# Transformer block with softmax and hierarchical attention, feed-forward and routed experts

A Trainium2 kernel in raw Bass, and a series of changes to it. Each change is traced through the code, then its result is given.

The kernel pushes four batches through a layer as a software pipeline: a first section, a loop of three turns over a body section, and a last section. `batches` emits this frame for each engine from its parts `rest`, `junction` and `head`, where `rest` and `junction` carry one batch on while the next is prepared, and `head` takes the next batch with the first one's experts beside it. `product_plan` gives every tensor-engine product a place in PSUM, and the semaphores `filled` and `drained` count each place's signalled products and its uses; the tensor engine asserts that its products follow the plan. Other hand-offs use named semaphores, whose awaited counts `Batch` computes from the section, the loop register and the number of batches ahead. In the second attention of `rest`, the vector engine also runs `stats0` and `norm0`, which prepare the following batch's `xn`.

## The inputs

The reference program's inputs, by name, type and shape:

~~~text
L0_attn_x: float32 [4, 512, 128]
L0_attn_Wq: float32 [128, 128]
L0_attn_Wk: float32 [128, 128]
L0_attn_Wv: float32 [128, 128]
L0_attn_Wo: float32 [128, 128]
L0_attn_bo: float32 [128]
L0_ffn_w_gate: int32 [384, 128]
L0_ffn_w_up: int32 [384, 128]
L0_ffn_w_down: int32 [128, 384]
L1_attn_w_qkv: float32 [3072, 128]
L1_attn_w_out: float32 [128, 1024]
L1_attn_b_out: float32 [128]
L1_ffn_g1: float32 [128]
L1_ffn_g2: float32 [128]
L1_ffn_w_down: float32 [128, 64]
L1_ffn_wq: float32 [64, 64]
L1_ffn_wk: float32 [64, 64]
L1_ffn_wv: float32 [64, 64]
L1_ffn_w_up: float32 [64, 128]
L1_ffn_router_w: float32 [128, 8]
L1_ffn_w1: float32 [8, 128, 256]
L1_ffn_w2: float32 [8, 256, 128]
L1_ffn_w3: float32 [8, 128, 256]
~~~

## The kernel

This version passes the check below. Parts that the changes do not touch are left out, as marked.

~~~python
from contextlib import ExitStack
import concourse.bass as bass
from concourse import mybir
import numpy as np
F32 = mybir.dt.float32
BF16 = mybir.dt.bfloat16
I32 = mybir.dt.int32
U32 = mybir.dt.uint32
ALU = mybir.AluOpType
ACT = mybir.ActivationFunctionType
AX = mybir.AxisListType
P = 128
BATCH, N, D = 4, 512, 128
T = N // P
H = 16
HD0, HD1, HDH = 8, 4, 64
HIDDEN = 384
FC0 = HIDDEN // P
EXPERTS, F = 8, 256
FC1 = F // P
BLOCK = 16
LEVELS = 4
LN_EPS, RMS_EPS, H_EPS = 1e-5, 1e-5, 1e-8
W_SCALE = 1.0 / 127.0
NEG = -1e30
R, C = 2, H // 2
G, GH = 4, 4
SLOT = 64
MROW = 48
Q_PARTS = (0, 1, 2, 0, 1, 0)
K_PARTS = (0, 0, 0, 1, 1, 2)
XT = T + 2
UNITS = G * XT // 2
SOFT = GH * T
P_RING = 6
L0_AT = 5
OT_AT = 6
MT_AT = 3
LAG = 3
MAXIMA = G * SOFT
MAX_FROM = 4
MAX1_FROM = 3
BANK, PLACES = 4, 12
def sharing(place):
    return [BANK + 2 * place, BANK + 2 * place + 1] if place < BANK else [(place - BANK) // 2]
SMAX_BANKS, MT_BANK = ((0, 1, 2), (2, 3)), 3
ST_BANKS, O_T_BANKS, O_BANKS = ((0, 1, 2, 3), (0, 1, 2)), ((4, 5), (3, 5)), ((6, 7), (6, 6))
SPREAD_BANK, HOUT_BANK = 7, 4
NORM0_AT = 34
ENDINGS = {1: ("asum",)}
for _t in range(T):
    ENDINGS.update({6 + 6 * _t: ("spread", _t, 0), 8 + 6 * _t: ("spread", _t, 1), 11 + 6 * _t: ("hout", _t)})
def pieces_at(u):
    g = u // 3 + 1
    if g >= G:
        return []
    return projections(g)[4 * (u % 3):4 * (u % 3 + 1)]
def projections(g):
    return [("hqk", g, cc, side, ext) for cc in range(2) for side in range(2) for ext in range(2)] + \
        [("hv", g, tp) for tp in range(XT // 2)]
def in_turn(pieces, steps):
    order = []
    for k in range(max(len(pieces), len(steps))):
        order += [("piece", p) for p in pieces[k:k + 1]] + [("step", n) for n in steps[k:k + 1]]
    return order
def maxima_at(u):
    if u < MAX1_FROM:
        return [], []
    lo, hi = [(u + k - MAX1_FROM) * MAXIMA // (UNITS - MAX1_FROM) for k in range(2)]
    return list(range(lo, (lo + hi) // 2)), list(range((lo + hi) // 2, hi))
def beside_places():
    def hidden(e, fc):
        return [("hidden", e, fc, k) for k in range(2)]
    def output(e, tiles=range(T)):
        return [("output", e, t) for t in tiles]
# ... lines 76 to 92 left out
BESIDE = beside_places()
EXPERT_ORDER = [item for items in BESIDE.values() for item in items]
def product_plan():
    plans = {}
    state = {}
    def begin(section):
        state.update(plan={}, uses=[0] * PLACES, signals=[0] * PLACES, order=[])
        plans[section] = (state["plan"], state["uses"], state["signals"])
    def use(place, *key, signalled=True):
        order = state["order"]
        since = order[len(order) - order[::-1].index(place):] if place in order else order
        shared = {o: state["uses"][o] for o in sharing(place) if o in since or place not in order}
        state["uses"][place] += 1
        state["signals"][place] += signalled
        order.append(place)
        state["plan"][key] = (place, state["uses"][place], state["signals"][place], shared)
    def expert(kind, e, *piece):
        if kind == "hidden" and piece[1] == 0:
            use(1 + piece[0] if e < MAX_FROM else 2, "ehid", e, piece[0])
        if kind == "output" and piece[0] == 0:
            use(BANK + 6 + e % 2, "ey", e)
    def beside(on, place):
        for item in BESIDE.get(place, []) if on else []:
            expert(*item)
    def maxima(a, n):
        g, i = divmod(n, SOFT)
        use(BANK + SMAX_BANKS[a][n % len(SMAX_BANKS[a])], "smax", a, g, i)
        if g and i == MT_AT:
            use(BANK + MT_BANK, "mT", a, g - 1)
        if n == MAXIMA - 1:
            use(BANK + MT_BANK, "mT", a, G - 1)
    def attention(a):
        for n in range(MAXIMA + LAG):
            g, i = divmod(n, SOFT)
            if g < G:
                use(BANK + ST_BANKS[a][n % len(ST_BANKS[a])], "st", a, g, i)
            if i == LAG and g < G:
                use(BANK + O_T_BANKS[a][g % 2], "oT", a, g, signalled=False)
            if g and i == OT_AT:
                use(BANK + O_BANKS[a][(g - 1) % 2], "o", a, g - 1)
            if a == 1 and n in ENDINGS:
                ending(*ENDINGS[n])
        use(BANK + O_BANKS[a][(G - 1) % 2], "o", a, G - 1)
    def ending(kind, *piece):
        if kind != "hout":
            use(BANK + SPREAD_BANK, kind, *piece)
        elif piece[0] == 0:
            use(BANK + HOUT_BANK, "hout")
    def junction(b, n):
        if n:
            use(BANK + 2, "xnT")
        if b:
            use(BANK + O_BANKS[1][0], "aoT", 1)
        if n:
            use(0, "rope", 0)
        if b:
            use(BANK + 4, "up1")
        if n:
            use(BANK + 3, "v0")
            use(3, "rope", 1)
        if b:
            use(BANK + 5, "tT")
            use(BANK + 4, "logit")
    def head(on):
        beside(on, "start")
        beside(on, "gate")
        for f in range(FC0):
            use((0, 3)[f % 2], "ffn", f)
        beside(on, "ffn")
        for n in range(MAXIMA):
            maxima(0, n)
            beside(on, ("max", n))
        attention(0)
        use(BANK + O_BANKS[0][0], "aoT", 0)
        use(BANK + 0, "out0")
        beside(on, "out0")
        beside(on, "norm1")
        use(BANK + 1, "xn1T")
        beside(on, "xn1T")
        beside(on, "square")
        use(BANK + 3, "hT")
        beside(on, "hT")
        use(BANK + 0, "c")
        use(1, "rope", 2)
        use(BANK + 1, "v1")
    def rest():
        for key in projections(0):
            use(3, *key)
        for u in range(UNITS + 2):
            if u < UNITS:
                use(0, "hs", u)
                early, late = maxima_at(u)
                for n in early:
                    maxima(1, n)
            if u >= 2 and (u - 2) % 3 == 0:
                use(2, "hy", (u - 2) // 3, signalled=False)
            if u < UNITS:
                for kind, key in in_turn(pieces_at(u), late):
                    if kind == "piece":
                        use(3, *key)
                    else:
                        maxima(1, key)
        attention(1)
    begin("first")
    junction(False, True)
    head(False)
    begin("body")
    rest()
    junction(True, True)
    head(True)
    begin("last")
    rest()
    junction(True, False)
    for item in EXPERT_ORDER:
        expert(*item)
    return plans
PLANS = product_plan()
class Batch:
    def __init__(self, section, reg, ahead):
        self.section, self.reg, self.ahead = section, reg, ahead
    def count(self, per_batch, k):
        k += per_batch * self.ahead
        return k if self.section != "body" else self.reg * per_batch + k
    def plan_count(self, kind, place, k):
        first, body = PLANS["first"][kind][place], PLANS["body"][kind][place]
        if self.section == "first":
            return k
        if self.section == "last":
            return first + (BATCH - 1) * body + k
        return self.reg * body + (first + k)
RINGS = {"hqk", "hv"}
def ring_before(plan):
    reader = {"hqk": "act", "hv": "act"}
    last, found = {}, {}
    for key, (pair, *_) in plan.items():
        before = last.get(pair)
        found[key] = before is not None and reader.get(key[0], 0) == reader.get(before[0], 1)
        last[pair] = key
    return found
LAST_KIND = {section: ring_before(plan[0]) for section, plan in PLANS.items()}
def build(nc, dram, out):
    ctx = ExitStack()
    with ctx:
        def sb(name, shape, dt=F32):
            return ctx.enter_context(nc.sbuf_tensor(name, shape, dt))
        psum = ctx.enter_context(nc.psum_tensor("psum", [P, 8, N], F32))
        primed = []
        def sem(name, per_batch=0, prime=False):
            s = ctx.enter_context(nc.semaphore(name))
            if prime:
                primed.append(s)
            return s, per_batch, int(prime)
        w = {name: sb("w_" + name, shape) for name, shape in RESIDENT.items()}
        w_f = {name: sb("f_" + name, [P, HIDDEN]) for name in ("gate", "up", "down")}
        zeros = sb("zeros", [P, N], BF16)
# ... lines 248 to 304 left out
        filled = [sem(f"filled_{i}", prime=True) for i in range(PLACES)]
        drained = [sem(f"drained_{i}", prime=True) for i in range(PLACES)]
        setup_pool = sem("setup_pool")
        setup_dve = sem("setup_dve")
# ... lines 309 to 332 left out
        silu_done = sem("silu_done", FC0)
        esilu_done = sem("esilu_done", EXPERTS * FC1)
        base_done = sem("base_done", 1)
        coarse_done = sem("coarse_done", COARSE_STEPS)
        hmax_done = sem("hmax_done", UNITS)
        hsub_done = sem("hsub_done", UNITS)
        hexp_done = sem("hexp_done", UNITS)
        hsum_done = sem("hsum_done", UNITS)
        habd_done = sem("habd_done", UNITS)
        hpv_done = sem("hpv_done", UNITS, prime=True)
        arc_done = sem("arc_done", 1)
        wide_rc = sem("wide_rc", T)
        acc_done = sem("acc_done", 1)
        route_done = sem("route_done", ROUTE_STEPS)
        route_exp = sem("route_exp", 1)
        def nth(s, b, k):
            assert k + s[2] > 0
            return s[0], b.count(s[1], k + s[2])
        def fill(b, *key):
            place, _, signal, _ = PLANS[b.section][0][key]
            return filled[place][0], b.plan_count(2, place, signal + 1)
        def drain(b, *key):
            place, use, _, _ = PLANS[b.section][0][key]
            return drained[place][0], b.plan_count(1, place, use + 1)
        def room(b, *key):
            place, use, _, shared = PLANS[b.section][0][key]
            held = 2 if key[0] in RINGS and use > 1 and LAST_KIND[b.section][key] else 1
            return [(place, use - held)] + list(shared.items())
        def ends(b, *key):
            return filled[PLANS[b.section][0][key][0]][0], 1
        def frees(b, *key):
            return drained[PLANS[b.section][0][key][0]][0], 1
        def bank(b, *key):
            place, use, _, _ = PLANS[b.section][0][key]
            if place >= BANK:
                return place - BANK
            return 2 * place + (use % 2 if key[0] in RINGS else 0)
        def batches(engine, rest, junction, head, last):
            junction(None, Batch("first", 0, 0))
            head(Batch("first", 0, 0), None)
            copy = engine.alloc_register("turn")
            with engine.Fori(0, BATCH - 1) as reg:
                b, after = Batch("body", reg, 0), Batch("body", reg, 1)
                rest(b, after)
                engine.reg_mov(copy, reg)
                again = engine.snap(copy)
                b, after = Batch("body", again, 0), Batch("body", again, 1)
                junction(b, after)
                head(after, b)
            b = Batch("last", 0, BATCH - 1)
            rest(b, None)
            junction(b, None)
            last(b)
        def beside(moe, place, do):
            for item in BESIDE.get(place, []) if moe else []:
                do(moe, *item)
        def apart(dve, at):
            dve.memset(scratch[:, at:at + 1], 0.0)
        block = ctx.enter_context(nc.Block())
        @block.sync
        def _(sp):
            x_v = dram["x"].rearrange("b (t p) d -> b p t d", p=P)
            out_v = out.rearrange("b (t p) d -> b p t d", p=P)
            def stack(b, a):
                hd = (HD0, HD1)[a]
                rows = hd * C
                for r in range(R):
                    to = qs[SLOT * r + MROW:SLOT * r + MROW + 2, C * r:C * (r + 1), :]
                    sp.dma_start(to, zeros[0:2 * C, :]).then_inc(stack_in[a][0], 16)
                    if a == 1:
                        used = 6 * HD1
                        for p0 in range(used, MROW, 16):
                            n = min(16, MROW - p0)
                            sp.dma_start(ks[SLOT * r + p0:SLOT * r + p0 + n, :, :], zeros[0:n * C, :])\
                                .then_inc(stack_in[a][0], 16)
                for side, (dst, order) in enumerate(((qs, Q_PARTS), (ks, K_PARTS))):
                    sp.wait_ge(*nth(lo_done, b, side + 1 if a == 0 else 3))
                    for s, part in enumerate(order):
                        for r in range(R):
                            p0 = SLOT * r + hd * s
                            if side == 0:
                                to = qs[p0:p0 + hd, C * r:C * (r + 1), :]
                            else:
                                to = ks[p0:p0 + hd, :, :]
                            src = parts[rows * r:rows * (r + 1), side, part, :] if a == 0 else \
                                parts[64 * side + rows * r:64 * side + rows * (r + 1), 0, part, :]
                            sp.dma_start(to, src).then_inc(stack_in[a][0], 16)
            def maxima_rows(b, a, g):
# ... lines 421 to 436 left out
            def store(b, last_expert):
                sp.wait_ge(*last_expert)
                sp.dma_start(out_v[bass.ds(b.count(1, 0), 1), :, :, :].rearrange("a p t d -> (a p) t d"),
                             x1[:, :, :]).then_inc(out_done[0], 16)
            def head(b, moe):
                stacks(b, 0)
                rows(b, 0)
                if moe:
                    store(moe, drain(moe, "ey", EXPERTS - 1))
                stacks(b, 1)
            def rest(b, after):
                if after:
                    sp.wait_ge(*nth(base_done, b, 1))
                    load_x(after)
                rows(b, 1)
            load_x(Batch("first", 0, 0))
            sp.wait_ge(setup_dve[0], SETUP_DVE)
            sp.wait_ge(setup_pool[0], SETUP_POOL)
            batches(sp, rest, lambda b, after: None, head, lambda b: store(b, drain(b, "ey", EXPERTS - 1)))
            sp.wait_ge(out_done[0], 16 * BATCH + out_done[2])
        @block.gpsimd
        def _(pool):
# ... lines 459 to 475 left out
            def norm0(b):
# ... lines 477 to 479 left out
                pool.tensor_tensor(x_sb[:, :, :], x_sb[:, :, :],
                                   w["bo"][:, :].unsqueeze(1).to_broadcast([P, T, D]), ALU.add)\
                    .then_inc(xb_done[0], 1)
            def head(b, moe):
                pool.wait_ge(*nth(stats1_done, b, 2 * T))
                inverse_root(b, 1, rstd_done, 0, mv[1][:, :, 1], 0)
                pool.wait_ge(*nth(ss_done, b, T))
                inverse_root(b, 1, rstd_done, 1, rms[:, :], 1)
                pool.wait_ge(*drain(b, "xn1T"))
                pool.wait_ge(*nth(hpv_done, b, 0))
                src, at, width = xn1T[:, :], 0, N // 2
                for level in range(1, LEVELS + 1):
                    pair = src.rearrange("p (n two) -> p n two", two=2)
                    if level > 1:
                        pool.wait_ge(*nth(coarse_done, b, level - 1))
                    pool.tensor_tensor(sums[:, at:at + width], pair[:, :, 0], pair[:, :, 1], ALU.add)\
                        .then_inc(coarse_done[0], 1)
                    src, at, width = sums[:, at:at + width], at + width, width // 2
                pool.wait_ge(*nth(coarse_done, b, LEVELS))
                at, to = 0, 0
                for level in range(1, LEVELS + 1):
                    width = N >> level
                    halves = sums[:, at:at + width].rearrange("p (k two i) -> p k two i", two=2, i=BLOCK)
                    half = width // 2
                    for kind, (odd, power) in enumerate(((1, level), (0, level), (0, 0))):
                        scale = w["halves"][:, power:power + 1].unsqueeze(2)\
                            .to_broadcast([P, half // BLOCK, BLOCK])
                        pool.tensor_tensor(
                            coarse[:, kind, to:to + half].rearrange("p (k i) -> p k i", i=BLOCK),
                            halves[:, :, odd, :], scale, ALU.mult).then_inc(coarse_done[0], 1)
                    at, to = at + width, to + half
            def rest(b, after):
                pool.wait_ge(*nth(xn1_done, b, T))
                pool.wait_ge(*nth(out_done, b, 0))
                pool.tensor_tensor(x1[:, :, :], x_sb[:, :, :],
                                   w["b_out"][:, :].unsqueeze(1).to_broadcast([P, T, D]), ALU.add)\
                    .then_inc(base_done[0], 1)
                for u in range(UNITS):
                    pool.wait_ge(*nth(hmax_done, b, u + 1))
                    pool.tensor_tensor(s32[:, u % 2, :, :], s32[:, u % 2, :, :],
                                       hmx[:, u % 2, :].unsqueeze(2).to_broadcast([P, 2 * GH, 32]),
                                       ALU.subtract).then_inc(hsub_done[0], 1)
                if after:
                    norm0(after)
            def junction(b, after):
                if not b:
                    norm0(after)
                    return
                pool.wait_ge(*nth(ss_done, b, 2 * T))
                inverse_root(b, 1, rstd_done, 2, rms[:, :], 1)
                pool.wait_ge(*drain(b, "up1"))
                pool.wait_ge(*drain(b, "hout"))
                pool.tensor_tensor(x1[:, :, :], x1[:, :, :], x2[:, :, :], ALU.add).then_inc(acc_done[0], 1)
# ... lines 533 to 539 left out
        def _(act):
# ... lines 541 to 557 left out
            def attention(b, a):
                for g in range(G):
                    for i in range(SOFT):
                        n = (a * G + g) * SOFT + i
                        width = N - (i % T) * P
                        act.wait_ge(*fill(b, "st", a, g, i))
                        act.wait_ge(*nth(pv_done, b, max(n - P_RING + 1, 0)))
                        act.activation(probs[:, n % P_RING, 0:width], psum[:, bank(b, "st", a, g, i), 0:width],
                                       ACT.Exp, scale=(1.0 / HD0, 1.0 / HD1 ** 0.5)[a])\
                            .then_inc(*frees(b, "st", a, g, i))
                        if i == LAG and g:
                            output(b, a, g - 1)
                output(b, a, G - 1)
# ... lines 571 to 573 left out
            def output(b, a, g):
# ... lines 575 to 577 left out
                act.activation(o_sb[:, :], psum[:, bank(b, "oT", a, g), :], ACT.Copy).then_inc(*frees(b, "oT", a, g))
            def expert(b, kind, e, *piece):
                if kind == "output" or piece[1] == 0:
                    return
# ... lines 582 to 587 left out
                act.activation(esilu[fc], psum[:, bank(b, "ehid", e, fc), :], ACT.Silu)\
                    .then_inc(esilu_done[0], 1)
            def junction(b, after):
                if after:
                    act.wait_ge(*fill(after, "xnT"))
                    act.activation(xnT[:, :], psum[:, bank(after, "xnT"), :], ACT.Copy)\
                        .then_inc(*frees(after, "xnT"))
                if b:
                    take_ao(b, 1)
                if after:
                    act.wait_ge(*fill(after, "v0"))
                    act.activation(v_aug[:, :, :, 0:HD0],
                                   psum[:, bank(after, "v0"), :].rearrange("p (t h d) -> p t h d", t=T, h=H),
                                   ACT.Copy).then_inc(*frees(after, "v0"))
                    split(after, 0, rot[:, 0, :], 0)
                if b:
                    act.wait_ge(*fill(b, "tT"))
                    act.activation(hT[:, :], psum[:, bank(b, "tT"), :], ACT.Copy, scale=w["g2"][:, 0:1])\
                        .then_inc(*frees(b, "tT"))
                if after:
                    split_rest(after, 0, rot[:, 0, :], 0)
                    split(after, 1, rot[:, 2, :], 1)
                    split_rest(after, 1, rot[:, 2, :], 1)
                if b:
                    act.wait_ge(*nth(route_done, b, ROUTE_SUB))
                    act.activation(route[:, 1, :, :], route[:, 0, :, :], ACT.Exp).then_inc(route_exp[0], 1)
            def head(b, moe):
                beside(moe, "start", expert)
                beside(moe, "gate", expert)
# ... lines 617 to 643 left out
                act.activation(v_aug[:, :, :, 0:HD1],
                               psum[:, bank(b, "v1"), 0:T * 64].rearrange("p (t h d) -> p t h d", t=T, h=H),
                               ACT.Copy).then_inc(*frees(b, "v1"))
            def rest(b, after):
                def take(key):
                    g = key[1]
# ... lines 650 to 680 left out
            def last(b):
                for item in EXPERT_ORDER:
                    expert(b, *item)
# ... lines 684 to 736 left out
        def _(dve):
# ... lines 738 to 819 left out
            def maxima_step(b, a, n):
                g, i = divmod(n, SOFT)
                row_maxima(b, a, g, i)
                if g and i == MT_AT:
                    negate_maxima(b, a, g - 1)
                if n == MAXIMA - 1:
                    negate_maxima(b, a, G - 1)
            def attention(b, a, after):
                for n in range(MAXIMA):
                    g, i = divmod(n, SOFT)
                    if g and i == OT_AT:
                        normalise(b, a, g - 1)
                    if after and n == NORM0_AT:
                        stats0(after)
                    if after and n == NORM0_AT + 8:
                        norm0(after)
                    if a == 1 and n in ENDINGS:
                        ending(b, *ENDINGS[n])
                normalise(b, a, G - 1)
            def widen(b, t):
                dve.tensor_copy(rc_wide[:, t % 2, :, :],
                                a_rc[:, 1, t, :].unsqueeze(2).to_broadcast([P, H, HDH]))\
                    .then_inc(wide_rc[0], 1)
            def ending(b, kind, *piece):
                if kind == "asum":
                    dve.wait_ge(*fill(b, "asum"))
                    dve.tensor_scalar(a_rc[:, 0, :, :], psum[:, bank(b, "asum"), 0:T * H].rearrange(
# ... lines 847 to 851 left out
                    widen(b, 1)
                elif kind == "spread":
                    t, half = piece
                    y = wide[:, 4 * half:4 * half + 4, t * P:(t + 1) * P]
# ... lines 856 to 862 left out
                elif piece[0] == T - 1:
                    dve.wait_ge(*nth(base_done, b, 1))
                    dve.wait_ge(*fill(b, "hout"))
                    dve.tensor_tensor(x1[:, :, :], psum[:, bank(b, "hout"), :].rearrange("p (t d) -> p t d", t=T),
                                      x1[:, :, :], ALU.add).then_inc(*frees(b, "hout"))
            def expert(b, kind, e, *piece):
                if kind == "output":
                    if piece[0] == T - 1:
                        add_expert(dve, b, e)
# ... lines 872 to 876 left out
                dve.tensor_tensor(wide[:, 2 * (e % 2) + fc, :], psum[:, bank(b, "ehid", e, fc) + 1, :],
                                  esilu[fc], ALU.mult).then_inc(*frees(b, "ehid", e, fc))
            def junction(b, after):
                if not b:
                    stats0(after)
                    norm0(after)
                if b:
                    dve.wait_ge(*fill(b, "up1"))
                    dve.tensor_tensor(x2[:, :, :], psum[:, bank(b, "up1"), :].rearrange("p (t d) -> p t d", t=T),
                                      xn1[:, :, :], ALU.add).then_inc(*frees(b, "up1"))
                    dve.wait_ge(*drain(b, "up1"))
                    square_sums(b, 1, x2)
                if after:
                    rotate(after, 0, 0, "rope0", 0)
                if b:
                    rms_norm(b, 3, x2)
                if after:
                    rotate(after, 1, 2, "rope0", 1)
                    split(after, 0, 0, 0)
                    split(after, 1, 2, 1)
                if b:
                    router_start(dve, b)
            def head(b, moe):
                beside(moe, "start", expert)
                if moe:
# ... lines 902 to 931 left out
            def rest(b, after):
                def extract(u):
                    kind = 0 if u % 3 < 2 else 1
                    pair = psum[:, bank(b, "hs", u):bank(b, "hs", u) + 2, :].rearrange("p k (h n) -> p (k h) n", n=P)
                    dve.wait_ge(*fill(b, "hs", u))
                    if u >= 2:
                        dve.wait_ge(*nth(hexp_done, b, u - 1))
                    for q in range(4):
                        rows = slice(32 * q, 32 * q + 32)
                        ins = dve.tensor_tensor(
                            s32[rows, u % 2, :, :], pair[rows, :, rows],
                            w["band"][rows, kind, :].unsqueeze(1).to_broadcast([32, 2 * GH, 32]), ALU.add)
                    ins.then_inc(*frees(b, "hs", u))
                    dve.wait_ge(*drain(b, "hs", u))
                    dve.tensor_reduce(hmx[:, u % 2, :], s32[:, u % 2, :, :], AX.X, ALU.max)\
                        .then_inc(hmax_done[0], 1)
                def turn(u):
                    g, tp = u // 3, u % 3
                    dve.wait_ge(*nth(hexp_done, b, u + 1))
                    dve.tensor_reduce(
                        a_sum[:, 2 * tp:2 * tp + 2, GH * g:GH * (g + 1)].rearrange("p t (c r) -> p r t c", r=R),
                        a32[:, u % 2, :, :].rearrange("p (r t c) n -> p r t c n", r=R, t=2), AX.X, ALU.add)\
                        .then_inc(hsum_done[0], 1)
                    if u >= 2:
                        dve.wait_ge(*nth(hpv_done, b, u - 1))
                    for q in range(4):
                        rows = slice(32 * q, 32 * q + 32)
                        ins = dve.transpose(a_bd[rows, u % 2, :, rows], a32[rows, u % 2, :, :])
                    ins.then_inc(habd_done[0], 1)
                for u in range(UNITS + 1):
                    early, late = maxima_at(u) if u < UNITS else ([], [])
                    for n in early:
                        maxima_step(b, 1, n)
                    if u < UNITS:
                        extract(u)
                    if u:
                        turn(u - 1)
                    for n in late:
                        maxima_step(b, 1, n)
                attention(b, 1, after)
            def last(b):
                for n, item in enumerate(EXPERT_ORDER):
                    if n == len(BESIDE["start"]):
                        router_end(dve, b)
                    expert(b, *item)
            batches(dve, rest, junction, head, last)
        @block.tensor
        def _(pe):
            ident = w["ident"][:, :]
            used = {"first": [], "body": [], "last": []}
            seen = {}
            def product(b, *key):
                used[b.section].append(key)
                for place, n in room(b, *key):
                    if n > seen.get((b.section, place), -1):
                        pe.wait_ge(drained[place][0], b.plan_count(1, place, n + 1))
                        seen[b.section, place] = n
                return bank(b, *key)
            def turn4(b, key, src, ready, n0, parts_of=P):
                k = product(b, *key)
                for t in range(T):
                    if ready is not None:
                        pe.wait_ge(*nth(ready, b, n0 + t + 1))
                    ins = pe.transpose(psum[0:parts_of, k, t * P:(t + 1) * P], src[:, t, 0:parts_of], ident)
                ins.then_inc(*ends(b, *key))
            def scores_q(b, a, g, i):
                r, cc, t = i // (SOFT // R), i // T % (GH // R), i % T
                c = g * GH // R + cc
                k = product(b, "smax", a, g, i)
                pe.matmul(psum[:, k, 0:(t + 1) * P], qs[:, C * r + c, t * P:(t + 1) * P],
                          ks[:, c, 0:(t + 1) * P], start=True, stop=True)
                pe.matmul(psum[:, k, t * P:(t + 1) * P], ident_b[:, :], hidden[:, 0, :], start=False, stop=True,
                          skip_group_check=True).then_inc(*ends(b, "smax", a, g, i))
            def turn_maxima(b, a, g):
                k = product(b, "mT", a, g)
                pe.wait_ge(*drain(b, "smax", a, g, SOFT - 1))
                pe.transpose(psum[0:SOFT, k, 0:P], maxima[:, g % 2, :], ident).then_inc(*ends(b, "mT", a, g))
            def scores_k(b, a, g, i):
                j, kb = i // T, i % T
                h = g * GH + j
                k = product(b, "st", a, g, i)
                if i == 0:
                    pe.wait_ge(*nth(m_in[g], b, 16 * M_DMAS * (a + 1)))
                pe.matmul(psum[:, k, 0:N - kb * P], ks[:, h // R, kb * P:(kb + 1) * P],
# ... lines 1016 to 1026 left out
            def turn_output(b, a, g):
# ... lines 1028 to 1031 left out
                ins.then_inc(*ends(b, "o", a, g))
            def ending(b, kind, *piece):
                if kind == "asum":
                    k = product(b, "asum")
                    pe.wait_ge(*nth(hsum_done, b, UNITS))
                    for t in range(T):
                        to = psum[:, k, t * H:(t + 1) * H]
# ... lines 1039 to 1042 left out
                    ins.then_inc(*ends(b, "asum"))
                elif kind == "spread":
                    t, half = piece
                    k = product(b, "spread", t, half)
# ... lines 1047 to 1051 left out
                    ins.then_inc(*ends(b, "spread", t, half))
                else:
                    t = piece[0]
                    k = bank(b, "hout")
# ... lines 1056 to 1064 left out
            def maxima_step(b, a, n):
                g, i = divmod(n, SOFT)
                if n == 0:
                    pe.wait_ge(*nth(stack_in[a], b, 16 * STACK_DMAS[a]))
                scores_q(b, a, g, i)
                if g and i == MT_AT:
                    turn_maxima(b, a, g - 1)
                if n == MAXIMA - 1:
                    turn_maxima(b, a, G - 1)
            def attention(b, a):
                for n in range(MAXIMA + LAG):
                    g, i = divmod(n, SOFT)
                    if g < G:
                        scores_k(b, a, g, i)
                    if i == LAG and g < G:
                        product(b, "oT", a, g)
                    if n >= LAG:
                        weigh(b, a, *divmod(n - LAG, SOFT))
                    if g and i == OT_AT:
                        turn_output(b, a, g - 1)
                    if a == 1 and n in ENDINGS:
                        ending(b, *ENDINGS[n])
                turn_output(b, a, G - 1)
            def turn_ao(b, a):
# ... lines 1089 to 1092 left out
                ins.then_inc(*ends(b, "aoT", a))
            def expert(b, kind, e, *piece):
                if kind == "hidden":
                    fc, i = piece
                    k = bank(b, "ehid", e, fc)
# ... lines 1098 to 1106 left out
                if t == 0:
                    product(b, "ey", e)
                    for fc in range(FC1 if e < MAX_FROM else 1):
                        pe.wait_ge(*drain(b, "ehid", e, FC1 - 1 - fc))
                for fc in range(FC1):
# ... lines 1112 to 1120 left out
            def rope(b, k):
# ... lines 1122 to 1125 left out
                ins.then_inc(*ends(b, "rope", k))
            def junction(b, after):
                if after:
                    turn4(after, ("xnT",), xn, xn_done, 0)
# ... lines 1130 to 1148 left out
                if b:
# ... lines 1150 to 1155 left out
                    ins.then_inc(*ends(b, "logit"))
            def head(b, moe):
                beside(moe, "start", expert)
                beside(moe, "gate", expert)
# ... lines 1160 to 1204 left out
            def rest(b, after):
                def project(key):
                    k = product(b, *key)
                    g = key[1]
                    if key[0] == "hqk":
                        _, _, cc, side, ext = key
                        lhs = w["qkv"][:, side * H * HDH + (2 * g + cc) * P:][:, 0:P]
                        if g == 0 and ext == 1:
                            pe.wait_ge(*nth(coarse_done, b, COARSE_STEPS))
                        rhs, n = (xn1T[:, :], N) if ext == 0 else (coarse[:, side, :], 2 * P)
                        pe.matmul(psum[:, k, 0:n], lhs, rhs, start=True, stop=True).then_inc(*ends(b, *key))
                        return
                    for i in range(2):
                        t = 2 * key[2] + i
                        lhs = xn1T[:, t * P:(t + 1) * P] if t < T else \
                            coarse[:, 2, (t - T) * P:(t - T + 1) * P]
                        ins = pe.matmul(psum[:, k, i * GH * HDH:(i + 1) * GH * HDH], lhs,
                                        w["qkv"][:, 2 * H * HDH + g * GH * HDH:][:, 0:GH * HDH],
                                        start=True, stop=True)
                    ins.then_inc(*ends(b, *key))
                def hscores(u, steps):
                    g, tp = u // 3, u % 3
                    k = product(b, "hs", u)
                    if tp == 0:
                        pe.wait_ge(*drain(b, "hqk", g, 1, 1, 1))
                    for i in range(2):
                        t = 2 * tp + i
                        for j in range(GH):
                            rows = slice(64 * (j % 2), 64 * (j % 2) + 64)
                            m = 2 * i + j // 2
                            for n in steps[:1] if GH * i + j else []:
                                maxima_step(b, 1, n)
                            del steps[:1 if GH * i + j else 0]
                            ins = pe.matmul(psum[:, k + j % 2, m * P:(m + 1) * P],
                                            qT[g % 2][rows, j // 2, t * P:(t + 1) * P],
                                            kT[g % 2][rows, j // 2, t * P:(t + 1) * P], start=True, stop=True)
                    ins.then_inc(*ends(b, "hs", u))
                    assert not steps
                def hweigh(u):
# ... lines 1244 to 1249 left out
                    for i in range(2):
                        t = 2 * tp + i
                        for j in range(GH):
                            rows = slice(64 * (j % 2), 64 * (j % 2) + 64)
                            y = psum[rows, k + j // 2, :]
                            v = v_h[:, g % 2, t, j * HDH:(j + 1) * HDH]
                            at = 0
                            for level in (range(0, 1) if t < T else range(1, 2) if t == T
                                          else range(2, LEVELS + 1)):
                                if level == 0:
                                    to, n = y[:, t * P:(t + 1) * P], P
                                    rhs = a_bd[:, u % 2, (j % 2) * GH + 2 * i + j // 2, :]
                                else:
                                    span = 2 * BLOCK << level
                                    n = N // span * BLOCK
                                    to = y.rearrange("p (k s) -> p k s", s=span)[
                                        :, :, span // 2 + (1 << level) - 1:span:1 << level]
                                    rhs = a_bd[:, u % 2, (j % 2) * GH + 2 * i + j // 2, at:at + n]\
                                        .rearrange("p (k i) -> p k i", i=BLOCK)
                                    at += n
                                ins = pe.matmul(to, v, rhs, start=(t == 0), stop=(level == LEVELS),
                                                skip_group_check=True)
                    ins.then_inc(hpv_done[0], 1)
                for key in projections(0):
                    project(key)
                for u in range(UNITS + 2):
                    if u < UNITS:
                        early, late = maxima_at(u)
                        hscores(u, early)
                    if u >= 2:
                        hweigh(u - 2)
                    if u < UNITS:
                        for kind, key in in_turn(pieces_at(u), late):
                            if kind == "piece":
                                project(key)
                            else:
                                maxima_step(b, 1, key)
                attention(b, 1)
            def last(b):
                for item in EXPERT_ORDER:
                    expert(b, *item)
            batches(pe, rest, junction, head, last)
            for section, keys in used.items():
                plan = list(PLANS[section][0])
                assert keys == plan, [(section, u, k) for u, k in zip(keys, plan) if u != k][:3]
M_DMAS = 2 * R
STACK_DMAS = (2 * 6 * R + R, 2 * 6 * R + R + 2 * R)
COARSE_STEPS = LEVELS * 4
ROUTE_SUB = T + 1
ROUTE_STEPS = 2 * T + 12
SETUP_DVE = 2 + R + 4
SETUP_POOL = 7
RESIDENT = {
    "qk0": [P, 4, P], "v0": [P, P], "o0": [P, P], "rope0": [P, 2, N], "ident": [P, P],
    "bo": [P, P], "neg_half": [P, T], "eps": [P, 2, T], "halves": [P, LEVELS + 1],
    "qkv": [P, 3 * H * HDH], "out": [P, 8, P], "b_out": [P, P], "g1": [P, 1], "g2": [P, 1],
    "down1": [P, 64], "qk1": [64, 2, P], "v1": [64, 64], "up1": [64, P], "router": [P, EXPERTS],
    "w1": [P, EXPERTS, F], "w3": [P, EXPERTS, F], "w2": [P, EXPERTS * FC1, P],
    "rope1": [P, 2, N], "band": [P, 2, 32], "scatter": [P, 2, N], "numbers": [P, EXPERTS],
}
FIRST = ["qk0", "ident", "v0", "gate", "up", "rope0", "o0", "down", "bo", "neg_half", "eps"]
REST = [k for k in RESIDENT if k not in FIRST]
# ... lines 1312 to 1320 left out
def constants():
# ... lines 1322 to 1326 left out
    c["halves"] = np.tile((0.5 ** np.arange(LEVELS + 1)).astype(np.float32), (P, 1))
# ... lines 1328 to 1332 left out
    for level in range(1, LEVELS + 1):
        i = 0 if level == 1 else 1
        span = 2 * BLOCK << level
        for k in range(N // span):
# ... lines 1337 to 1340 left out
    c["numbers"] = np.tile(np.arange(EXPERTS, dtype=np.float32), (P, 1))
    return c
def swapped(order):
    return order ^ 1
def kernel(**inputs):
    import concourse.bacc as bacc
    from concourse.bass_utils import run_bass_kernel_spmd
    a = {k: np.asarray(v) for k, v in inputs.items()}
    o0, o1 = head_order(HD0), head_order(HD1)
    def chunks(m):
# ... lines 1351 to 1372 left out
    for name, v in arrays.items():
        v = np.ascontiguousarray(v)
        sent[f"in_{name}"] = v
        dram[name] = nc.dram_tensor(f"in_{name}", v.shape, mybir.dt.from_np(v.dtype), kind="ExternalInput").ap()
    out = nc.dram_tensor("out", (BATCH, N, D), F32, kind="ExternalOutput").ap()
# ... lines 1378 to 1380 left out
~~~

## The check

Each version is built for the chip and then run in the instruction-level simulator with its race detector on. The run must end, and the outputs must be finite and agree with the reference within bounds. A version can fail by a data race (a PSUM bank conflict among them), a semaphore race, a deadlock, NaN or inf, wrong values, a read of memory that it has not written, or a refusal by the build. The simulator fills memory that was never written with NaN and refuses most reads of bytes that still belong to an earlier tile.

## Change 1, to the kernel above

~~~diff
--- before.py
+++ after.py
@@ -181,13 +181,13 @@
         for u in range(UNITS + 2):
             if u < UNITS:
                 use(0, "hs", u)
-                early, late = maxima_at(u)
-                for n in early:
+                before, after = maxima_at(u)
+                for n in before:
                     maxima(1, n)
             if u >= 2 and (u - 2) % 3 == 0:
                 use(2, "hy", (u - 2) // 3, signalled=False)
             if u < UNITS:
-                for kind, key in in_turn(pieces_at(u), late):
+                for kind, key in in_turn(pieces_at(u), after):
                     if kind == "piece":
                         use(3, *key)
                     else:
@@ -357,7 +357,8 @@
         def room(b, *key):
             place, use, _, shared = PLANS[b.section][0][key]
             held = 2 if key[0] in RINGS and use > 1 and LAST_KIND[b.section][key] else 1
-            return [(place, use - held)] + list(shared.items())
+            return [(drained[place][0], b.plan_count(1, place, use - held + 1))] + \
+                [(drained[o][0], b.plan_count(1, o, n + 1)) for o, n in shared.items()]
         def ends(b, *key):
             return filled[PLANS[b.section][0][key][0]][0], 1
         def frees(b, *key):
@@ -370,15 +371,11 @@
         def batches(engine, rest, junction, head, last):
             junction(None, Batch("first", 0, 0))
             head(Batch("first", 0, 0), None)
-            copy = engine.alloc_register("turn")
             with engine.Fori(0, BATCH - 1) as reg:
-                b, after = Batch("body", reg, 0), Batch("body", reg, 1)
-                rest(b, after)
-                engine.reg_mov(copy, reg)
-                again = engine.snap(copy)
-                b, after = Batch("body", again, 0), Batch("body", again, 1)
-                junction(b, after)
-                head(after, b)
+                for part in (rest, junction, lambda b, after: head(after, b)):
+                    engine.get_value_cache().barrier()
+                    own = reg
+                    part(Batch("body", own, 0), Batch("body", own, 1))
             b = Batch("last", 0, BATCH - 1)
             rest(b, None)
             junction(b, None)
@@ -979,13 +976,10 @@
         def _(pe):
             ident = w["ident"][:, :]
             used = {"first": [], "body": [], "last": []}
-            seen = {}
             def product(b, *key):
                 used[b.section].append(key)
-                for place, n in room(b, *key):
-                    if n > seen.get((b.section, place), -1):
-                        pe.wait_ge(drained[place][0], b.plan_count(1, place, n + 1))
-                        seen[b.section, place] = n
+                for free in room(b, *key):
+                    pe.wait_ge(*free)
                 return bank(b, *key)
             def turn4(b, key, src, ready, n0, parts_of=P):
                 k = product(b, *key)
@@ -1274,12 +1268,12 @@
                     project(key)
                 for u in range(UNITS + 2):
                     if u < UNITS:
-                        early, late = maxima_at(u)
-                        hscores(u, early)
+                        before, after = maxima_at(u)
+                        hscores(u, before)
                     if u >= 2:
                         hweigh(u - 2)
                     if u < UNITS:
-                        for kind, key in in_turn(pieces_at(u), late):
+                        for kind, key in in_turn(pieces_at(u), after):
                             if kind == "piece":
                                 project(key)
                             else:
~~~

The change renames two locals in the plan's and the tensor engine's `rest`, makes `room` return semaphore waits that `product` issues without `seen`, and replaces the copied turn register with a cache barrier per part. Two things are to be checked: whether each wait from `room` asks for a `drained` count reached before that product, and whether counts built from `reg` after each barrier belong to the current turn.

The removed loop waited on `drained[place][0]` for `plan_count(1, place, n + 1)`, with `n` equal to `use - held` for the own place and to the listed count for a shared one. `room` now returns these same pairs. `use` starts at 1 and `held` is 2 only where `use > 1`, so in the first section the smallest count asked is 1, which `prime=True` supplies. A wait that `seen` skipped asked for no more than an earlier wait of the same section, place and turn. `frees` only adds to `drained`, so such a wait is met when the tensor engine reaches it.

`Fori(0, BATCH - 1)` gives `reg` the values 0, 1 and 2, and `batches` writes no register inside the body. A cached value goes stale when its register is rewritten; `reg` changes only from turn to turn, and `barrier()` stands before each part, so each part's counts belong to the current turn.

The tensor engine's `rest` overwrites its own `after`, but its `attention(b, 1)` takes no following batch. The vector engine's `rest` keeps `early, late`, so in the body `attention(b, 1, after)` still receives one.

Verdict: it passes the check.

Result: the version passed the check.

## Change 2, to the kernel above

~~~diff
--- before.py
+++ after.py
@@ -181,13 +181,13 @@
         for u in range(UNITS + 2):
             if u < UNITS:
                 use(0, "hs", u)
-                early, late = maxima_at(u)
-                for n in early:
+                before, after = maxima_at(u)
+                for n in before:
                     maxima(1, n)
             if u >= 2 and (u - 2) % 3 == 0:
                 use(2, "hy", (u - 2) // 3, signalled=False)
             if u < UNITS:
-                for kind, key in in_turn(pieces_at(u), late):
+                for kind, key in in_turn(pieces_at(u), after):
                     if kind == "piece":
                         use(3, *key)
                     else:
@@ -959,14 +959,14 @@
                         ins = dve.transpose(a_bd[rows, u % 2, :, rows], a32[rows, u % 2, :, :])
                     ins.then_inc(habd_done[0], 1)
                 for u in range(UNITS + 1):
-                    early, late = maxima_at(u) if u < UNITS else ([], [])
-                    for n in early:
+                    before, after = maxima_at(u) if u < UNITS else ([], [])
+                    for n in before:
                         maxima_step(b, 1, n)
                     if u < UNITS:
                         extract(u)
                     if u:
                         turn(u - 1)
-                    for n in late:
+                    for n in after:
                         maxima_step(b, 1, n)
                 attention(b, 1, after)
             def last(b):
@@ -1274,12 +1274,12 @@
                     project(key)
                 for u in range(UNITS + 2):
                     if u < UNITS:
-                        early, late = maxima_at(u)
-                        hscores(u, early)
+                        before, after = maxima_at(u)
+                        hscores(u, before)
                     if u >= 2:
                         hweigh(u - 2)
                     if u < UNITS:
-                        for kind, key in in_turn(pieces_at(u), late):
+                        for kind, key in in_turn(pieces_at(u), after):
                             if kind == "piece":
                                 project(key)
                             else:
~~~

The change renames `early` and `late` to `before` and `after` in the `rest` functions of the product plan, the vector engine and the tensor engine. Two things are to be checked: whether the tensor engine's `product` calls still follow the order in `PLANS`, and whether the `after` that the vector engine's `rest` passes to `attention` is the following batch in the body and `None` in the last section.

The plan's `rest` and the tensor engine's `rest` unpack `maxima_at(u)` alike: at u = 3 the first list is 0 to 2 and the second 3 to 6. Both put the first list behind `hs` and interleave the second with `pieces_at(u)`. The plan's `rest` has no parameter, and the tensor engine calls `attention(b, 1)`. The rename moves no product.

The vector engine's loop is `for u in range(UNITS + 1)`, with u from 0 to 12, and it now assigns `after`, the parameter of `rest(b, after)`. At u = 12 the conditional yields `([], [])`, so `attention(b, 1, after)` receives an empty list. Both tests `if after and n == ...` are false, and the following batch gets neither `stats0` nor `norm0`, which prepare its `xn`.

`batches` keeps its own `after`. In the first body turn the tensor engine's junction therefore runs `turn4(after, ("xnT",), xn, xn_done, 0)` and waits for that batch's first `xn_done`. The vector engine's junction calls `norm0` only under `if not b`; here it waits on `fill(b, "up1")`, a product planned behind `xnT`. Neither engine moves again.

Verdict: it deadlocks.

Result: the version deadlocked.

~~~text
DeadlockException: Deadlock detected!
simulate(): machine quiescent with 10 timeline(s) still parked — deadlock:
  The program has branches, so an instruction said to be still to come may never run.
  Core 0: PL is stuck at I-447 (TensorTensor, kernel.py:472): stats0_done (Sem131) is 8 and must be >= 16. Everything found on this core that adds to it has run; DVE I-2701 (BNStatsAggregate, kernel.py:757) is the last in program order.
  Core 0: PE is stuck at I-6799 (Matmult, kernel.py:995): xn_done (Sem135) is 4 and must be >= 5. Everything found on this core that adds to it has run; DVE I-2706 (TensorScalarPtr, kernel.py:760) is the last in program order.
[cut]
~~~

## Change 3, on top of change 1

~~~diff
--- before.py
+++ after.py
@@ -956,14 +956,14 @@
                         ins = dve.transpose(a_bd[rows, u % 2, :, rows], a32[rows, u % 2, :, :])
                     ins.then_inc(habd_done[0], 1)
                 for u in range(UNITS + 1):
-                    early, late = maxima_at(u) if u < UNITS else ([], [])
-                    for n in early:
+                    before, after = maxima_at(u) if u < UNITS else ([], [])
+                    for n in before:
                         maxima_step(b, 1, n)
                     if u < UNITS:
                         extract(u)
                     if u:
                         turn(u - 1)
-                    for n in late:
+                    for n in after:
                         maxima_step(b, 1, n)
                 attention(b, 1, after)
             def last(b):
~~~

The change renames `early` and `late` to `before` and `after` in the unit loop of the vector engine's `rest`. Two things are to be checked: whether `attention(b, 1, after)` receives the value with which `rest` was called, so that `stats0` and `norm0` run where they must, and whether `maxima_step` runs on the vector engine in the order of the tensor engine's `smax` products.

`rest(b, after)` on the vector engine takes the following batch as `after`, and the unit loop now assigns that same name. The loop runs u = 0 to 12, and at u = 12, equal to `UNITS`, the conditional yields `([], [])`. `attention(b, 1, after)` therefore receives an empty list. The conditions at n = 34 and n = 42 are false, so `stats0(after)` and `norm0(after)`, the calls that prepare the next batch's `xn`, are not made in any body turn.

`maxima_step` still runs over the first list, then over the second: 0 to 2 and 3 to 6 at u = 3, up to 60 to 63 at u = 11. The tensor engine issues its `smax` products in this same rising order, so that place holds.

In the first body turn the tensor engine enters `junction` and its `turn4` on `xn` waits for the next batch's first `xn_done`. The plan puts `up1` behind `xnT`, so `up1` is never issued. The vector engine's junction, where `if not b` is false, waits on `fill(b, "up1")` and makes no other call of `norm0` ahead of it. Both engines stay parked: a deadlock.

Verdict: it deadlocks.

Result: the version deadlocked.

~~~text
DeadlockException: Deadlock detected!
simulate(): machine quiescent with 11 timeline(s) still parked — deadlock:
  The program has branches, so an instruction said to be still to come may never run.
  Core 0: PE is stuck at I-6710 (Matmult, kernel.py:989): xn_done (Sem135) is 4 and must be >= 5. Everything found on this core that adds to it has run; DVE I-2645 (TensorScalarPtr, kernel.py:757) is the last in program order.
  Core 0: PL is stuck at I-442 (TensorTensor, kernel.py:469): stats0_done (Sem131) is 8 and must be >= 16. Everything found on this core that adds to it has run; DVE I-2640 (BNStatsAggregate, kernel.py:754) is the last in program order.
[cut]
~~~

## Change 4, to the kernel above

~~~diff
--- before.py
+++ after.py
@@ -181,13 +181,13 @@
         for u in range(UNITS + 2):
             if u < UNITS:
                 use(0, "hs", u)
-                early, late = maxima_at(u)
-                for n in early:
+                before, after = maxima_at(u)
+                for n in before:
                     maxima(1, n)
             if u >= 2 and (u - 2) % 3 == 0:
                 use(2, "hy", (u - 2) // 3, signalled=False)
             if u < UNITS:
-                for kind, key in in_turn(pieces_at(u), late):
+                for kind, key in in_turn(pieces_at(u), after):
                     if kind == "piece":
                         use(3, *key)
                     else:
@@ -370,13 +370,9 @@
         def batches(engine, rest, junction, head, last):
             junction(None, Batch("first", 0, 0))
             head(Batch("first", 0, 0), None)
-            copy = engine.alloc_register("turn")
             with engine.Fori(0, BATCH - 1) as reg:
                 b, after = Batch("body", reg, 0), Batch("body", reg, 1)
                 rest(b, after)
-                engine.reg_mov(copy, reg)
-                again = engine.snap(copy)
-                b, after = Batch("body", again, 0), Batch("body", again, 1)
                 junction(b, after)
                 head(after, b)
             b = Batch("last", 0, BATCH - 1)
@@ -959,14 +955,14 @@
                         ins = dve.transpose(a_bd[rows, u % 2, :, rows], a32[rows, u % 2, :, :])
                     ins.then_inc(habd_done[0], 1)
                 for u in range(UNITS + 1):
-                    early, late = maxima_at(u) if u < UNITS else ([], [])
-                    for n in early:
+                    before, after = maxima_at(u) if u < UNITS else ([], [])
+                    for n in before:
                         maxima_step(b, 1, n)
                     if u < UNITS:
                         extract(u)
                     if u:
                         turn(u - 1)
-                    for n in late:
+                    for n in after:
                         maxima_step(b, 1, n)
                 attention(b, 1, after)
             def last(b):
@@ -1274,12 +1270,12 @@
                     project(key)
                 for u in range(UNITS + 2):
                     if u < UNITS:
-                        early, late = maxima_at(u)
-                        hscores(u, early)
+                        before, after = maxima_at(u)
+                        hscores(u, before)
                     if u >= 2:
                         hweigh(u - 2)
                     if u < UNITS:
-                        for kind, key in in_turn(pieces_at(u), late):
+                        for kind, key in in_turn(pieces_at(u), after):
                             if kind == "piece":
                                 project(key)
                             else:
~~~

The change renames `early` and `late` to `before` and `after` in three `rest` functions, and lets `junction` and `head` use the `Batch` pair built from `reg` instead of a snapped copy. Two things are to be checked: whether counts that `junction` and `head` derive from `reg` are held correctly through the loop body, and whether the vector engine's `attention` receives the following batch as `after`.

`again` was a snapshot of a register that `reg_mov` had just loaded from `reg`, so it held the same number. Now one pair, `Batch("body", reg, 0)` and `Batch("body", reg, 1)`, serves all three parts. No line of `batches` writes `reg` inside the body; it takes 0, 1 and 2 over the three turns. The counts of `junction` and `head` are those of the current turn, so that place holds.

On the vector engine, `rest(b, after)` now also unpacks `maxima_at(u)` into `before, after`. Its loop ends at u = 12, where the value is `([], [])`, so `attention(b, 1, after)` is called with `[]`. Its guards at `NORM0_AT` = 34 and at 42 fail, and `stats0` and `norm0` are skipped for the following batch.

The rebinding is local to `rest`, so `junction(b, after)` still receives the real batch. There the tensor engine's `turn4` waits for an `xn_done` count of that batch, which the skipped `norm0` would have led to. The vector engine waits on `fill(b, "up1")`, and `up1` follows `xnT` in the plan. With `b` set, the junction's `norm0(after)` is not called either, so the first body turn deadlocks.

Verdict: it deadlocks.

Result: the version deadlocked.

~~~text
DeadlockException: Deadlock detected!
simulate(): machine quiescent with 11 timeline(s) still parked — deadlock:
  The program has branches, so an instruction said to be still to come may never run.
  Core 0: PE is stuck at I-6690 (Matmult, kernel.py:991): xn_done (Sem135) is 4 and must be >= 5. Everything found on this core that adds to it has run; DVE I-2645 (TensorScalarPtr, kernel.py:756) is the last in program order.
  Core 0: PL is stuck at I-442 (TensorTensor, kernel.py:468): stats0_done (Sem131) is 8 and must be >= 16. Everything found on this core that adds to it has run; DVE I-2640 (BNStatsAggregate, kernel.py:753) is the last in program order.
[cut]
~~~
